# A change to a kernel

A Trainium2 kernel in raw Bass. Each change is traced through the code before it is run; then its result is given, and at the end why.

## The inputs

From the reference program:

~~~python
kernel_name = 'mk_cond_seq_d2_seqx_r8_b1f871'
~~~

The reference program's inputs, by name, type and shape:

~~~text
x: float32 [2, 512, 128]
cond_1024: float32 [2, 128]
L0_cond_norm1_w: float32 [128]
L0_cond_film1_w: float32 [128, 256]
L0_cond_film1_b: float32 [256]
L0_cond_q_w: float32 [128, 128]
L0_cond_q_b: float32 [128]
L0_cond_k_w: float32 [128, 128]
L0_cond_k_b: float32 [128]
L0_cond_v_w: float32 [128, 128]
L0_cond_v_b: float32 [128]
L0_cond_proj_w: float32 [128, 128]
L0_cond_proj_b: float32 [128]
L0_cond_norm2_w: float32 [128]
L0_cond_film2_w: float32 [128, 256]
L0_cond_film2_b: float32 [256]
L0_cond_mlp_w1: float32 [128, 512]
L0_cond_mlp_b1: float32 [512]
L0_cond_mlp_w2: float32 [512, 128]
L0_cond_mlp_b2: float32 [128]
L1_cond_W_ada: float32 [128, 128]
L1_cond_b_ada: float32 [128]
L1_cond_ln1_g: float32 [128]
L1_cond_ln1_b: float32 [128]
L1_cond_Wqkv: float32 [3072, 128]
L1_cond_qn_g: float32 [64]
L1_cond_qn_b: float32 [64]
L1_cond_kn_g: float32 [64]
L1_cond_kn_b: float32 [64]
L1_cond_Wout: float32 [128, 1024]
L1_cond_mlp_g: float32 [128]
L1_cond_mlp_b: float32 [128]
L1_cond_Wgate: float32 [8, 128]
L1_cond_fc1s: float32 [8, 512, 128]
L1_cond_b1s: float32 [8, 512]
L1_cond_fc2s: float32 [8, 128, 512]
L1_cond_b2s: float32 [8, 128]
~~~

## The kernel

This version passes the check below. Parts that the changes do not touch are left out, as marked.

~~~python
from contextlib import ExitStack
import concourse.bass as bass
from concourse import mybir
P = 128
F32 = mybir.dt.float32
F32R = mybir.dt.float32r
BF16 = mybir.dt.bfloat16
I32 = mybir.dt.int32
ALU = mybir.AluOpType
ACT = mybir.ActivationFunctionType
AX = mybir.AxisListType.X
BYTES = {F32: 4, F32R: 4, BF16: 2, I32: 4}
ROWS = {}
for _name, _n in (("cond", 2), ("norm1_w", 1), ("film1_b", 2), ("q_b", 1), ("k_b", 1), ("norm2_w", 1),
                  ("film2_b", 2), ("mlp_b1", 4), ("b_ada", 1), ("ln1_g", 1), ("ln1_b", 1), ("kq_g", 1),
                  ("kq_b", 1), ("mlp_g", 1), ("mlp_b", 1), ("b1s", 32)):
    ROWS[_name] = (sum(n for _, n in ROWS.values()), _n)
NROWS = sum(n for _, n in ROWS.values())
def wait(eng, semaphore, value):
    if isinstance(value, int) and value <= 0:
        return
    eng.wait_ge(semaphore, value)
def spread(ap, shape):
    return ap.unsqueeze(len(shape) - 1).to_broadcast(shape)
def film_attention_then_expert_choice(
# ... lines 26 to 29 left out
    B, N, D = x.shape
    TOK = B * N
    TC = TOK // P
    NC = N // P
    HD = qn_g.shape[0]
    H = Wqkv.shape[0] // 3 // HD
    WC = Wqkv.shape[0] // P
    KC = H * HD // P
    HID = mlp_w1.shape[1]
    HC = HID // P
    E, DD, _ = fc1s.shape
    CAP = TOK // E
    DC = DD // P
    UNITS = H * B
    PER = 4
    STEPS = UNITS // PER
    EPS0, EPS1 = 1e-6, 1e-5
    BITS = 30
    DIGIT = 3
    CANDS = (1 << DIGIT) - 1
    DIGITS = BITS // DIGIT
    NOWHERE = 255.0
    assert D == P and CAP == P and B == 2 and NC == 4 and HD == 64 and HC == DC == 4 and E == 8
    ctx = ExitStack()
    with ctx:
        class Area:
            def __init__(self, start):
                self.at = start
            def __call__(self, name, shape, dt=F32):
                size = BYTES[dt]
                for n in shape[1:]:
                    size *= n
                t = nc.alloc_sbuf_tensor_at(name, shape, dt, offset=self.at)
                self.at += (size + 31) // 32 * 32
                return t
        def sem(name):
            return ctx.enter_context(nc.semaphore(name))
        bank = [ctx.enter_context(nc.psum_tensor(f"bank{i}", [P, 512], F32)) for i in range(6)]
        pair = ctx.enter_context(nc.psum_tensor("pair", [P, 2, 512], F32))
        bank += [pair[:, 0, :], pair[:, 1, :]]
        keep = Area((nc.sbuf_base + 31) // 32 * 32)
        ident = keep("ident", [P, P])
        ones_bf = keep("ones_bf", [P, P], BF16)
        before_bf = keep("before_bf", [P, P], BF16)
        iota_row = keep("iota_row", [P, P])
        minus_half = keep("minus_half", [P, TC])
        rows = keep("rows", [NROWS, P])
        cols = keep("cols", [P, NROWS])
        affine = keep("affine", [P, 3, 2, B])
        silu = keep("silu", [P, 3, B])
        b2_all = keep("b2_all", [P, E, D])
        x_blk = keep("x_blk", [P, TC, D])
        x_att = keep("x_att", [P, TC, D])
# ... lines 83 to 93 left out
        x_in = early("x_in", [P, TC, D])
# ... lines 95 to 110 left out
        film1 = early("film1", [P, 2 * D])
        film2 = early("film2", [P, 2 * D])
        wq0 = early("wq0", [P, D])
        wk0 = early("wk0", [P, D])
        wv0 = early("wv0", [P, D])
        wp0 = early("wp0", [P, D])
        w10 = early("w10", [P, HID])
        w20 = early("w20", [P, HC, D])
        wada = early("wada", [P, D])
        wada_T = early("wada_T", [P, D])
# ... lines 121 to 181 left out
        cand = moe("cand", [P, CANDS, E], I32)
        next_offset = moe("next_offset", [P, CANDS, E], I32)
        hit = moe("hit", [P, CANDS, E])
        next_base = moe("next_base", [P, CANDS, E], I32)
        offset = moe("offset", [P, 2, CANDS, E])
        w_slot = moe("w_slot", [P, E])
        rows_in, films_in, wada_in, x_loaded, qkvo_in, bcast_in, mlp_in, wqkv_in, wout_in, fc_in = (
            sem(n) for n in ("rows_in", "films_in", "wada_in", "x_loaded", "qkvo_in", "bcast_in", "mlp_in",
                             "wqkv_in", "wout_in", "fc_in"))
        consts = sem("consts")
        act_step, dve_step, pool_step = sem("act_step"), sem("dve_step"), sem("pool_step")
        cols_T, cols_ready, cond_exp, silu_ready, ada_T, ada_copied, ada_done, affine_ready = (
            sem(n) for n in ("cols_T", "cols_ready", "cond_exp", "silu_ready", "ada_T",
                             "ada_copied", "ada_done", "affine_ready"))
        norm_in, norm_sq, norm_ss, norm_rstd, norm_done, norm_T, h_act, h_dve, h_split = (
            sem(n) for n in ("norm_in", "norm_sq", "norm_ss", "norm_rstd", "norm_done", "norm_T",
                             "h_act", "h_dve", "h_split"))
        xpb_ready, xmb_ready = sem("xpb_ready"), sem("xmb_ready")
        qkv0_done, q0_ready, k0_ready, v0_ready = (
            sem(n) for n in ("qkv0_done", "q0_ready", "k0_ready", "v0_ready"))
# ... lines 202 to 233 left out
        fc1_done, gelu_done, fc2_done, y_ready, sum_done, final_ready, stored = (
            sem(n) for n in ("fc1_done", "gelu_done", "fc2_done", "y_ready", "sum_done", "final_ready",
                             "stored"))
        def col(name, i=0):
            return cols[:, ROWS[name][0] + i:ROWS[name][0] + i + 1]
        as_row = lambda v: v.rearrange("(a d) -> a d", d=P)
        row_loads = [(rows[ROWS[name][0]:ROWS[name][0] + ROWS[name][1], :], src) for name, src in (
            ("cond", cond), ("norm1_w", as_row(norm1_w)), ("film1_b", as_row(film1_b)), ("q_b", as_row(q_b)),
            ("k_b", as_row(k_b)), ("norm2_w", as_row(norm2_w)), ("film2_b", as_row(film2_b)),
            ("mlp_b1", as_row(mlp_b1)), ("b_ada", as_row(b_ada)), ("ln1_g", as_row(ln1_g)),
            ("ln1_b", as_row(ln1_b)), ("mlp_g", as_row(mlp_g)), ("mlp_b", as_row(mlp_b)),
            ("b1s", b1s.rearrange("e (a d) -> (e a) d", d=P)))]
        for name, halves in (("kq_g", (kn_g, qn_g)), ("kq_b", (kn_b, qn_b))):
            r = ROWS[name][0]
            for half, v in enumerate(halves):
                row_loads.append((rows[r:r + 1, half * HD:half * HD + HD], v.rearrange("(a d) -> a d", a=1)))
        block = ctx.enter_context(nc.Block())
        @block.sync
        def _(sp):
            for dst, src in row_loads[0::2]:
                sp.dma_start(dst, src).then_inc(rows_in, 16)
            sp.dma_start(film1[:, :], film1_w).then_inc(films_in, 16)
            sp.dma_start(film2[:, :], film2_w).then_inc(films_in, 16)
            sp.dma_start(wada[:, :], W_ada).then_inc(wada_in, 16)
            for t, src in ((wq0, q_w), (wk0, k_w), (wv0, v_w), (wp0, proj_w)):
                sp.dma_start(t[:, :], src).then_inc(qkvo_in, 16)
            for t, src in ((vb0, v_b), (pb0, proj_b), (mb0, mlp_b2)):
                sp.dma_start(t[:, :], src.rearrange("(a d) -> a d", a=1).to_broadcast([P, D]))\
                  .then_inc(bcast_in, 16)
            sp.dma_start(w10[:, :], mlp_w1).then_inc(mlp_in, 16)
            sp.dma_start(w20[:, :, :], mlp_w2.rearrange("(c p) d -> p c d", p=P)).then_inc(mlp_in, 16)
            sp.dma_start(o_all[:, 0, :], Wout).then_inc(wout_in, 16)
            sp.dma_start(wgate[:, :], Wgate).then_inc(wout_in, 16)
            sp.dma_start(b2_all[:, :, :], b2s.unsqueeze(0).to_broadcast([P, E, D])).then_inc(fc_in, 16)
            sp.wait_ge(qkv_done, 1)
            sp.wait_ge(h_split, 2)
            sp.wait_ge(w_split, 1)
            sp.dma_start(fc1_raw[:, :, :, :], fc1s.rearrange("e (c p) d -> p e c d", p=P)).then_inc(fc_in, 16)
            sp.dma_start(fc2_raw[:, :, :], fc2s.rearrange("e d h -> d e h")).then_inc(fc_in, 16)
            for half in range(2):
                sp.wait_ge(final_ready, half + 1)
                sp.dma_start(out[half].rearrange("(c p) d -> p c d", p=P),
                             final[:, half * NC:half * NC + NC, :]).then_inc(stored, 16)
            sp.wait_ge(stored, 32)
        @block.gpsimd
        def _(pool):
            steps = [0]
            def link(ins):
                steps[0] += 1
                ins.then_inc(pool_step, 1)
                pool.wait_ge(pool_step, steps[0])
# ... lines 285 to 291 left out
            pool.iota(iota_row[:, :], [[1, P]], base=0, channel_multiplier=0,
                      allow_small_or_imprecise_dtypes=True).then_inc(consts, 1)
            pool.memset(v_s[:, :, :, HD:HD + 1], 1.0).then_inc(consts, 1)
            pool.wait_ge(consts, 2)
            def norm_scale(k, b, eps):
                pool.wait_ge(norm_ss, 2 * k + b + 1)
                at = slice(b * NC, b * NC + NC)
                link(pool.tensor_scalar(meansq[:, at], sumsq[:, at], 1.0 / D, eps, ALU.mult, ALU.add))
                pool.tensor_tensor(rstd[:, at], meansq[:, at], minus_half[:, at], ALU.pow).then_inc(norm_rstd, 1)
            norm_scale(0, 0, EPS0)
            norm_scale(0, 1, EPS0)
            pool.wait_ge(x_loaded, 16)
            pool.wait_ge(bcast_in, 48)
            pool.wait_ge(norm_done, 2)
            bias = lambda t: t[:, :].unsqueeze(1).to_broadcast([P, TC, D])
            pool.tensor_tensor(x_in[:, :, :], x_in[:, :, :], bias(pb0), ALU.add).then_inc(xpb_ready, 1)
            norm_scale(1, 0, EPS0)
            norm_scale(1, 1, EPS0)
# ... lines 310 to 321 left out
            def unit_scale(u):
                wait(pool, ss_done, u + 1)
                wait(pool, normed, u)
                wait(pool, lows_done, u)
                pool.tensor_tensor(qk_rstd[:, :, :].rearrange("p c t -> p (c t)"),
                                   qk_ms[:, :, :].rearrange("p c t -> p (c t)"),
                                   minus_half[:, 0:2 * NC], ALU.pow).then_inc(rstd_done, 1)
            def unit_low(u, slot):
                wait(pool, highs_done, u + 1)
                wait(pool, split_done, u - 1)
                wait(pool, scores_done, 4 * u - 4)
                pool.tensor_tensor(lows[:, slot, :], kq32[:, :], k_s[:, slot, :].bitcast(F32),
                                   ALU.subtract).then_inc(lows_done, 1)
            def body(i, last=False):
                for j in range(PER):
                    u = i * PER + j
                    if not (last and j == PER - 1):
                        unit_low(u + 1, (j + 1) % 2)
                    if not (last and j >= PER - 2):
                        unit_scale(u + 2)
# ... lines 342 to 361 left out
                    last = pool.tensor_scalar(onehot[:, c, e, :], iota_row[:, :], slot_of[:, c, e:e + 1], None,
                                              ALU.is_equal)
                last.then_inc(hot_pool, 1)
        @block.scalar
        def _(act):
            act.dma_start(x_in[:, :, :], x.rearrange("b (c p) d -> p (b c) d", p=P)).then_inc(x_loaded, 16)
            for dst, src in row_loads[1::2]:
                act.dma_start(dst, src).then_inc(rows_in, 16)
            act.dma_start(wqkv_raw[:, :, :], Wqkv.rearrange("(c p) d -> p c d", p=P)).then_inc(wqkv_in, 16)
            act.wait_ge(x_loaded, 16)
            def square(src, b):
                act.activation(sq0[:, b * NC:b * NC + NC, :], src[:, b * NC:b * NC + NC, :], ACT.Square)\
                   .then_inc(norm_sq, 1)
            square(x_in, 0)
            square(x_in, 1)
            act.wait_ge(cols_ready, 1)
            act.activation(silu[:, 0, :], cols[:, 0:B], ACT.Exp, scale=-1.0).then_inc(cond_exp, 1)
            def into_h(k):
                act.wait_ge(norm_T, 2 * k + 1)
                if k == 0:
                    act.wait_ge(affine_ready, 1)
                act.activation(h_T[:, 0:N], bank[1][:, :], ACT.Identity, bias=affine[:, k, 1, 0:1],
                               scale=affine[:, k, 0, 0:1]).then_inc(h_act, 1)
            into_h(0)
            for b in range(B):
                act.wait_ge(qkv0_done, 3 * b + 2)
                act.activation(kT0[:, b * N:b * N + N], bank[5 + b][:, :], ACT.Identity, bias=col("k_b"))\
                   .then_inc(k0_ready, 1)
            def turned0(g):
                act.wait_ge(pT0_done, g + 1)
                wait(act, o0_done, g - 1)
                act.activation(pT0[:, g % 2, :, :].rearrange("p c n -> p (c n)"), bank[3 + g % 2][:, :],
                               ACT.Copy).then_inc(pT0_copied, 1)
# ... lines 395 to 421 left out
            for n in range(B * HC):
                b, c = n // HC, n % HC
                act.wait_ge(u0_done, n + 1)
                act.activation(u0[:, c, b * N:b * N + N], bank[3 + n % 2][:, :], ACT.Gelu,
                               bias=col("mlp_b1", c)).then_inc(gelu0_done, 1)
            act.wait_ge(consts, 2)
            act.activation(table_call[:, 0:1], minus_half[:, 0:1], ACT.Exp)
# ... lines 429 to 434 left out
            def unit_in(u, j):
                wait(act, qkv_done, u + 1)
                wait(act, sq_summed, u)
                act.activation(qk_sq[:, :, :, :].rearrange("p c t d -> p c (t d)"), qkv[:, :, 0:2 * HD],
                               ACT.Square).then_inc(sq_done, 1)
                wait(act, pv_done, 4 * u - 12)
                act.activation(v_s[:, j % PER, :, 0:HD], qkv[:, :, 2 * HD:3 * HD], ACT.Copy)\
                   .then_inc(v_copied, 1)
            def unit_affine(u):
                wait(act, kqT_done, u + 1)
                wait(act, lows_done, u)
                act.activation(kq32[:, :], bank[5][:, :], ACT.Identity, bias=col("kq_b"), scale=col("kq_g"))\
                   .then_inc(kq_affine, 1)
            def chunk_exp(g, c):
                wait(act, max_done, g + 1)
                wait(act, probsT_done, g - 1)
                act.activation(probs[:, c % 2, :], bank[c % 2][:, :], ACT.Exp, bias=negmax[:, c:c + 1])\
                   .then_inc(exp_done, 1)
            def copy_probs(g, c):
                wait(act, probsT_done, g + 1)
                wait(act, pv_done, g - 1)
                act.activation(probs_T[:, c % 2, :, :].rearrange("p c n -> p (c n)"), bank[2 + c % 2][:, :],
                               ACT.Copy).then_inc(probs_copied, 1)
            def body(i, first=False, last=False):
                for j in range(PER):
                    u = i * PER + j
                    for c in range(NC):
                        g = u * NC + c
                        if c == 0 and not (last and j == PER - 1):
                            unit_affine(u + 1)
                        if c == 1 and not (last and j >= PER - 2):
                            unit_in(u + 2, j + 2)
                        if not (first and j == 0 and c < 2):
                            copy_probs(g - 2, c)
                        chunk_exp(g, c)
# ... lines 470 to 490 left out
            for n in range(2 * E):
                act.wait_ge(fcT_done, n + 1)
                dst = fc1_T[:, n, :] if n < E else fc2_T[:, n - E, :, :].rearrange("p c d -> p (c d)")
                act.activation(dst, bank[1 + n % 4][:, :], ACT.Copy).then_inc(fcT_copied, 1)
            for c in range(TC):
                for q in range(2):
# ... lines 497 to 500 left out
                    if c == TC - 1:
                        act.wait_ge(xg_done, q + 1)
                        act.activation(xg[:, 4 * q:4 * q + 4, :].rearrange("p e n -> p (e n)"),
                                       bank[1 + q][:, :], ACT.Identity, bias=col("mlp_b"),
                                       scale=col("mlp_g")).then_inc(xg_ready, 1)
            for e in range(E):
                act.wait_ge(fc1_done, e + 1)
# ... lines 508 to 515 left out
        def _(dve):
            steps = [0]
            def link(ins):
                steps[0] += 1
                ins.then_inc(dve_step, 1)
                dve.wait_ge(dve_step, steps[0])
            def sum_squares(k, b):
                dve.wait_ge(norm_sq, 2 * k + b + 1)
                at = slice(b * NC, b * NC + NC)
                dve.tensor_reduce(sumsq[:, at], sq0[:, at, :], AX, ALU.add).then_inc(norm_ss, 1)
            def scaled(k, b, src):
                dve.wait_ge(norm_rstd, 2 * k + b + 1)
                at = slice(b * NC, b * NC + NC)
                dve.tensor_tensor(xn[:, at, :], src[:, at, :], spread(rstd[:, at], [P, NC, D]), ALU.mult)\
                   .then_inc(norm_done, 1)
            def into_h(k):
                dve.wait_ge(norm_T, 2 * k + 2)
                dve.tensor_scalar(h_T[:, N:TOK], bank[2][:, :], affine[:, k, 0, 1:2], affine[:, k, 1, 1:2],
                                  ALU.mult, ALU.add).then_inc(h_dve, 1)
            sum_squares(0, 0)
            sum_squares(0, 1)
            dve.wait_ge(cols_T, 1)
            link(dve.tensor_copy(cols[:, :], bank[0][:, 0:NROWS]))
            r = ROWS["kq_g"][0]
            dve.tensor_scalar(cols[HD:P, r:r + 2], cols[HD:P, r:r + 2], float(HD) ** -0.5, None, ALU.mult)\
               .then_inc(cols_ready, 1)
            dve.wait_ge(ada_T, 1)
            dve.tensor_copy(wada_T[:, :], bank[3][:, 0:P]).then_inc(ada_copied, 1)
            dve.wait_ge(cond_exp, 1)
            link(dve.tensor_scalar(silu[:, 0, :], silu[:, 0, :], 1.0, None, ALU.add))
            link(dve.reciprocal(silu[:, 1, :], silu[:, 0, :]))
            dve.tensor_tensor(silu[:, 2, :], silu[:, 1, :], cols[:, 0:B], ALU.mult).then_inc(silu_ready, 1)
            scaled(0, 0, x_in)
            scaled(0, 1, x_in)
            dve.wait_ge(ada_done, 1)
            for k, (fb, w) in enumerate((("film1_b", "norm1_w"), ("film2_b", "norm2_w"))):
                film = bank[4][:, 4 * k:4 * k + 4]
                link(dve.tensor_scalar(affine[:, k, 0, :], film[:, 0:B], col(fb), 1.0, ALU.add, ALU.add))
                dve.tensor_scalar(affine[:, k, 0, :], affine[:, k, 0, :], col(w), None, ALU.mult)
                dve.tensor_scalar(affine[:, k, 1, :], film[:, B:2 * B], col(fb, 1), None, ALU.add)
            for b in range(B):
                dve.tensor_copy(affine[:, 2, 0, b:b + 1], col("ln1_g"))
            link(dve.tensor_scalar(affine[:, 2, 1, :], bank[4][:, 8:8 + B], col("b_ada"), col("ln1_b"),
                                   ALU.add, ALU.add))
            dve.tensor_copy(silu[:, 0, :], silu[:, 2, :]).then_inc(affine_ready, 1)
            into_h(0)
            dve.wait_ge(bcast_in, 48)
            for b in range(B):
                dve.wait_ge(qkv0_done, 3 * b + 1)
                dve.tensor_scalar(qT0[:, b * N:b * N + N], bank[3 + b][:, :], col("q_b"), float(D) ** -0.5,
                                  ALU.add, ALU.mult).then_inc(q0_ready, 1)
                dve.wait_ge(qkv0_done, 3 * b + 3)
                dve.tensor_tensor(v0[:, b * NC:b * NC + NC, :],
                                  bank[(7, 0)[b]][:, :].rearrange("p (c d) -> p c d", d=D),
                                  vb0[:, :].unsqueeze(1).to_broadcast([P, NC, D]), ALU.add).then_inc(v0_ready, 1)
            def attended0(b):
                dve.wait_ge(o0_done, NC * (b + 1))
                dve.tensor_copy(oT0[:, b * N:b * N + N], bank[5 + b][:, :]).then_inc(o0_copied, 1)
            def batch_out0(b):
                dve.wait_ge(proj0_done, b + 1)
                dve.wait_ge(xpb_ready, 1)
                dve.tensor_tensor(x_mid[:, b * NC:b * NC + NC, :], x_in[:, b * NC:b * NC + NC, :],
                                  bank[(7, 0)[b]][:, :].rearrange("p (c d) -> p c d", d=D), ALU.add)\
                   .then_inc(mid_ready, 1)
            for g in range(TC + 1):
# ... lines 581 to 584 left out
                if g:
                    k = g - 1
                    dve.wait_ge(exp0_done, k + 1)
                    link(dve.reciprocal(soft0[:, k, 2:3], soft0[:, k, 1:2]))
                    dve.tensor_scalar(p0[:, k % 2, :], p0[:, k % 2, :], soft0[:, k, 2:3], None, ALU.mult)\
                       .then_inc(p0_ready, 1)
                if g == NC + 2:
                    attended0(0)
                if g == NC + 4:
                    batch_out0(0)
            attended0(1)
            sum_squares(1, 0)
            batch_out0(1)
# ... lines 598 to 602 left out
            link(dve.tensor_reduce(wmean[:, :, :], wqkv_T[:, :, 0:2, :], AX, ALU.add, negate=True))
            dve.tensor_scalar(wmean[:, :, :], wmean[:, :, :], 1.0 / HD, None, ALU.mult).then_inc(w_summed, 1)
            dve.wait_ge(w_centred, 1)
            dve.tensor_copy(w_hi[:, :, :], wqkv_T[:, :, :, :].rearrange("p h t d -> p h (t d)"))\
               .then_inc(w_centred, 1)
            def block_out(b):
                at = slice(b * NC, b * NC + NC)
                dve.wait_ge(y0_done, b + 1)
                dve.wait_ge(xmb_ready, 1)
                link(dve.tensor_tensor(x_blk[:, at, :], x_mid[:, at, :],
                                       bank[(7, 0)[b]][:, :].rearrange("p (c d) -> p c d", d=D), ALU.add))
                link(dve.tensor_reduce(centre[:, at], x_blk[:, at, :], AX, ALU.add, negate=True))
                link(dve.tensor_scalar(centre[:, at], centre[:, at], 1.0 / D, None, ALU.mult))
                dve.tensor_tensor(xn[:, at, :], x_blk[:, at, :], spread(centre[:, at], [P, NC, D]), ALU.add)\
                   .then_inc(norm_in, 1)
            def split_h(b):
                at = slice(b * N, b * N + N)
                dve.wait_ge((h_act, h_dve)[b], 3)
                link(dve.tensor_copy(h_hi[:, at], h_T[:, at]))
                dve.tensor_tensor(h_lo[:, at], h_T[:, at], h_hi[:, at].bitcast(F32), ALU.subtract)\
                   .then_inc(h_split, 1)
# ... lines 624 to 630 left out
            def unit_ss(u):
                wait(dve, sq_done, u + 1)
                dve.tensor_reduce(qk_ss[:, :, :], qk_sq[:, :, :, :], AX, ALU.add).then_inc(sq_summed, 1)
                wait(dve, sq_summed, u + 1)
                wait(dve, rstd_done, u)
                dve.tensor_scalar(qk_ms[:, :, :], qk_ss[:, :, :], 1.0 / HD, EPS1, ALU.mult, ALU.add)\
                   .then_inc(ss_done, 1)
            def unit_norm(u, slot):
                wait(dve, rstd_done, u + 1)
                wait(dve, v_copied, u + 1)
                wait(dve, kqT_done, u - 1)
                dve.tensor_tensor(qk_n[:, slot, :, :, :],
                                  qkv[:, :, 0:2 * HD].rearrange("p c (t d) -> p c t d", d=HD),
                                  spread(qk_rstd[:, :, :], [P, NC, 2, HD]), ALU.mult).then_inc(normed, 1)
            def unit_high(u, slot):
                wait(dve, kq_affine, u + 1)
                wait(dve, scores_done, 4 * u - 4)
                dve.tensor_copy(k_s[:, slot, :], kq32[:, :]).then_inc(highs_done, 1)
                wait(dve, highs_done, u + 1)
                dve.tensor_copy(q_s[0:HD, slot, :], k_s[HD:P, slot, :].bitcast(F32)).then_inc(q_hi_moved, 1)
            def unit_low(u, slot):
                wait(dve, lows_done, u + 1)
                dve.tensor_copy(q_s[HD:P, slot, :], lows[HD:P, slot, :].bitcast(F32))
                wait(dve, q_hi_moved, u + 1)
                dve.tensor_copy(k_s[HD:P, slot, :], k_s[0:HD, slot, :].bitcast(F32)).then_inc(split_done, 1)
            def chunk_max(g, s):
                wait(dve, scores_done, g + 1)
                dve.tensor_reduce(negmax[:, s:s + 1], bank[s % 2][:, :], AX, ALU.max, negate=True)\
                   .then_inc(max_done, 1)
            def unit_out(u, j, head):
                o = bank[4][:, 0:NC * (HD + 1)].rearrange("p (c w) -> p c w", c=NC)
                wait(dve, pv_done, 4 * u + 4)
                dve.reciprocal(o_rec[:, :], o[:, :, HD]).then_inc(o_rec_done, 1)
                wait(dve, o_rec_done, u + 1)
                b = j % B
                dve.tensor_tensor(o_all[:, b * NC:b * NC + NC, bass.ds(head * HD, HD)], o[:, :, 0:HD],
                                  spread(o_rec[:, :], [P, NC, HD]), ALU.mult).then_inc(o_normed, 1)
            def body(i, first=False, last=False):
                for j in range(PER):
# ... lines 670 to 727 left out
            for c in range(CANDS):
                start = (c + 1) << (BITS - DIGIT)
                dve.memset(offset[:, 0, c, :], float(start)).then_inc(digit_step, 1)
                dve.memset(cand[:, c, :], start).then_inc(digit_step, 1)
            dve.memset(thr[:, :], 0).then_inc(digit_step, 1)
            counts = bank[0][:, 0:CANDS * E].rearrange("p (c e) -> p c e", e=E)
            INITS, OPS = 1 + 2 * CANDS, 7
            def settle(n, slot):
# ... lines 736 to 743 left out
                dve.tensor_scalar(next_offset[:, :, :], offset[:, slot, :, :], 1.0 / (1 << DIGIT), None,
                                  ALU.mult).then_inc(digit_step, 1)
                dve.tensor_scalar(offset[:, 1 - slot, :, :], offset[:, slot, :, :], 1.0 / (1 << DIGIT), None,
                                  ALU.mult).then_inc(digit_step, 1)
                dve.wait_ge(digit_step, done + 1)
                dve.tensor_tensor(next_base[:, :, :], next_offset[:, :, :],
# ... lines 750 to 752 left out
                dve.scalar_tensor_tensor(out=hit[:, :, :], in0=counts, scalar=CAP - 0.5,
                                         in1=offset[:, slot, 0:1, :].to_broadcast([P, CANDS, E]),
                                         op0=ALU.is_ge, op1=ALU.mult).then_inc(digit_step, 1)
                dve.wait_ge(digit_step, done + 4)
                with nc.allow_low_precision(reason="whole numbers, at most 7 times a power of two"):
# ... lines 758 to 781 left out
            link(dve.scalar_tensor_tensor(out=slot_of[:, :, :].rearrange("p c e -> p (c e)"),
                                          in0=bank[0][:, 128:128 + TC * E], scalar=-NOWHERE,
                                          in1=taken[:, :, :].rearrange("p c e -> p (c e)"),
                                          op0=ALU.add, op1=ALU.mult))
            dve.tensor_scalar(slot_of[:, :, :], slot_of[:, :, :], NOWHERE, None, ALU.add).then_inc(slots_ready, 1)
            dve.wait_ge(slots_ready, 1)
            for c in range(TC // 4 * 3):
# ... lines 789 to 806 left out
            for half in range(2):
                dve.wait_ge(sumT_done, half + 1)
                dve.tensor_tensor(final[:, half * NC:half * NC + NC, :], x_att[:, half * NC:half * NC + NC, :],
                                  bank[1 + half][:, :].rearrange("p (c d) -> p c d", d=D), ALU.add)\
                   .then_inc(final_ready, 1)
        @block.tensor
        def _(pe):
            def turn4(dst, srcs):
                for n, s in enumerate(srcs):
                    last = pe.transpose(dst[:, n * P:n * P + P], s, ident[:, :])
                return last
            pe.wait_ge(consts, 1)
            pe.wait_ge(rows_in, 16 * len(row_loads))
            pe.transpose(bank[0][:, 0:NROWS], rows[:, :], ident[0:NROWS, 0:NROWS]).then_inc(cols_T, 1)
            pe.wait_ge(wada_in, 16)
            pe.transpose(bank[3][:, 0:P], wada[:, :], ident[:, :]).then_inc(ada_T, 1)
            pe.wait_ge(cols_ready, 1)
            pe.wait_ge(films_in, 32)
            for k, w in enumerate((film1, film2)):
                for part in range(2):
                    at = 4 * k + 2 * part
                    last = pe.matmul(bank[4][:, at:at + B], w[:, part * D:part * D + D], cols[:, 0:B],
                                     start=True, stop=True)
            pe.wait_ge(ada_copied, 1)
            pe.wait_ge(silu_ready, 1)
            pe.matmul(bank[4][:, 8:8 + B], wada_T[:, :], silu[:, 2, :], start=True, stop=True)\
              .then_inc(ada_done, 1)
            def turn_norm(k, b):
                pe.wait_ge(norm_done, 2 * k + b + 1)
                turn4(bank[1 + b], [xn[:, b * NC + c, :] for c in range(NC)]).then_inc(norm_T, 1)
            turn_norm(0, 0)
            turn_norm(0, 1)
            pe.wait_ge(qkvo_in, 64)
            pe.wait_ge(h_act, 1)
            for b in range(B):
                hb = h_T[:, b * N:b * N + N]
                if b == 1:
                    pe.wait_ge(h_dve, 1)
                pe.matmul(bank[3 + b][:, :], wq0[:, :], hb, start=True, stop=True).then_inc(qkv0_done, 1)
                pe.matmul(bank[5 + b][:, :], wk0[:, :], hb, start=True, stop=True).then_inc(qkv0_done, 1)
                for c in range(NC):
                    last = pe.matmul(bank[(7, 0)[b]][:, c * D:c * D + D],
# ... lines 849 to 851 left out
            def scores0(g):
                b = g // NC
                pe.wait_ge(q0_ready, b + 1)
                pe.wait_ge(k0_ready, b + 1)
                wait(pe, exp0_done, g - 1)
                pe.matmul(bank[1 + g % 2][:, :], qT0[:, g * P:g * P + P], kT0[:, b * N:b * N + N],
                          start=True, stop=True).then_inc(s0_done, 1)
            def turn0(g):
                pe.wait_ge(p0_ready, g + 1)
                if g < 2:
                    pe.wait_ge(q0_ready, 2)
                wait(pe, pT0_copied, g - 1)
                turn4(bank[3 + g % 2], [p0[:, g % 2, c * P:c * P + P] for c in range(NC)]).then_inc(pT0_done, 1)
            def mix0(g):
                b, n = g // NC, g % NC
                pe.wait_ge(pT0_copied, g + 1)
                pe.wait_ge(v0_ready, b + 1)
                for c in range(NC):
                    last = pe.matmul(bank[5 + b][:, n * P:n * P + P], v0[:, b * NC + c, :],
                                     pT0[:, g % 2, c, :], start=(c == 0), stop=(c == NC - 1))
                last.then_inc(o0_done, 1)
            def proj0(b):
                pe.wait_ge(o0_copied, b + 1)
                for c in range(NC):
                    last = pe.matmul(bank[(7, 0)[b]][:, c * D:c * D + D],
                                     oT0[:, (b * NC + c) * P:(b * NC + c + 1) * P], wp0[:, :],
                                     start=True, stop=True)
                last.then_inc(proj0_done, 1)
            for g in range(TC + 3):
                if g < TC:
                    scores0(g)
                if 2 <= g < TC + 2:
                    turn0(g - 2)
                if g >= 3:
                    mix0(g - 3)
                if g == NC + 3:
                    proj0(0)
            proj0(1)
            pe.wait_ge(wqkv_in, 16)
            pe.wait_ge(wout_in, 32)
            pe.wait_ge(o0_copied, 2)
            pe.wait_ge(mid_ready, 1)
            for n in range(WC // 4 + KC // 4):
                wait(pe, wT_copied, n - 1)
                src = [wqkv_raw[:, 4 * n + c, :] for c in range(4)] if n < WC // 4 else \
                    [o_all[:, 0, (4 * (n - WC // 4) + c) * P:(4 * (n - WC // 4) + c + 1) * P] for c in range(4)]
                turn4(bank[6 + n % 2], src).then_inc(wT_done, 1)
            pe.wait_ge(wT_copied, WC // 4 + KC // 4)
            pe.transpose(bank[6][:, 0:E], wgate[:, :], ident[0:E, 0:E]).then_inc(wT_done, 1)
            turn_norm(1, 0)
            turn_norm(1, 1)
            pe.wait_ge(mlp_in, 32)
            pe.wait_ge(h_act, 2)
            def up0(n):
                b, c = n // HC, n % HC
                if n == HC:
                    pe.wait_ge(h_dve, 2)
                wait(pe, gelu0_done, n - 1)
                pe.matmul(bank[3 + n % 2][:, :], w10[:, c * P:c * P + P], h_T[:, b * N:b * N + N],
                          start=True, stop=True).then_inc(u0_done, 1)
            def down0(b):
                pe.wait_ge(gelu0_done, HC * (b + 1))
                pe.wait_ge(wT_copied, WC // 4 + KC // 4)
                pe.wait_ge(mid_ready, 2)
                for c in range(NC):
                    for k in range(HC):
                        last = pe.matmul(bank[(7, 0)[b]][:, c * D:c * D + D],
                                         u0[:, k, (b * NC + c) * P:(b * NC + c + 1) * P], w20[:, k, :],
                                         start=(k == 0), stop=(k == HC - 1))
                last.then_inc(y0_done, 1)
# ... lines 922 to 932 left out
            def project(u, b, head):
                wait(pe, normed, u)
                wait(pe, v_copied, u)
                for c in range(NC):
                    at = (b * NC + c) * P
                    for n, (h_part, w_part) in enumerate(((h_hi, w_hi), (h_hi, w_lo), (h_lo, w_hi))):
                        last = pe.matmul(qkv[:, c, 0:3 * HD], h_part[:, at:at + P],
                                         w_part[:, bass.ds(head, 1), :].rearrange("p h w -> p (h w)"),
                                         start=(n == 0), stop=(n == 2))
                last.then_inc(qkv_done, 1)
            def turn_unit(u, slot):
                wait(pe, normed, u + 1)
                wait(pe, kq_affine, u)
                turn4(bank[5], [qk_n[:, slot, c, :, :].rearrange("p t d -> p (t d)") for c in range(NC)])\
                    .then_inc(kqT_done, 1)
            def scores(g, u, c, slot):
                if c == 0:
                    wait(pe, split_done, u + 1)
                wait(pe, exp_done, g - 1)
                at = slice(c * P, c * P + P)
                pe.matmul(bank[c % 2][:, :], q_s[:, slot, at], k_s[:, slot, :], start=True, stop=False)
                pe.matmul(bank[c % 2][:, :], q_s[0:HD, slot, at], lows[0:HD, slot, :], start=False, stop=True)\
                  .then_inc(scores_done, 1)
            def turn_probs(g, c):
                wait(pe, exp_done, g + 1)
                wait(pe, probs_copied, g - 1)
                turn4(bank[2 + c % 2], [probs[:, c % 2, k * P:k * P + P] for k in range(NC)])\
                    .then_inc(probsT_done, 1)
            def mix(g, u, c, slot):
                wait(pe, probs_copied, g + 1)
                if c == 0:
                    wait(pe, v_copied, u + 1)
                    wait(pe, o_normed, u)
                for k in range(NC):
                    last = pe.matmul(bank[4][:, c * (HD + 1):(c + 1) * (HD + 1)], probs_T[:, c % 2, k, :],
                                     v_s[:, slot, k, :], start=(k == 0), stop=(k == NC - 1))
                last.then_inc(pv_done, 1)
# ... lines 970 to 993 left out
            G = UNITS * NC
# ... lines 995 to 999 left out
            def turn_out(t):
                if t < 2:
                    pe.wait_ge(o_normed, UNITS)
                else:
                    pe.wait_ge(oT_act, t - 1)
                    pe.wait_ge(oT_dve, t - 1)
                for half in range(2):
                    turn4(bank[2 * (t % 2) + half],
                          [o_all[:, t, (4 * half + c) * P:(4 * half + c + 1) * P] for c in range(4)])\
                        .then_inc(oT_done, 1)
# ... lines 1010 to 1030 left out
            def turn_experts(n):
                wait(pe, fcT_copied, n - 3)
                src = [fc1_raw[:, n, c, :] for c in range(4)] if n < E else \
                    [fc2_raw[:, n - E, c * P:c * P + P] for c in range(4)]
                turn4(bank[1 + n % 4], src).then_inc(fcT_done, 1)
# ... lines 1036 to 1047 left out
            def before(at, mask, done):
                flat = lambda lo, hi: bank[0][:, at + lo * E:at + hi * E]
                pe.matmul(flat(0, TC), before_bf[:, :], mask[:, :, :].rearrange("p c e -> p (c e)"),
                          start=True, stop=False, skip_group_check=True)
                for c in range(TC - 1):
                    last = pe.matmul(flat(c + 1, TC).rearrange("p (c e) -> p c e", e=E), ones_bf[:, :],
                                     mask[:, c, :].unsqueeze(1).to_broadcast([P, TC - 1 - c, E]),
                                     start=False, stop=(c == TC - 2), skip_group_check=True)
                last.then_inc(done, 1)
# ... lines 1057 to 1083 left out
            def slot_weights(e):
                wait(pe, wslot_ready, e)
                for c in range(TC):
                    last = pe.matmul(bank[0][:, 256 + 2 * e:258 + 2 * e], onehot[:, c, e, :], gate_r[:, c, e, :],
                                     start=(c == 0), stop=(c == TC - 1))
                last.then_inc(wslot_done, 1)
            def up(e):
                if e < 2:
                    pe.wait_ge(xg_ready, 2)
                wait(pe, gelu_done, e - 1)
                for c in range(DC):
                    last = pe.matmul(bank[1 + e % 2][:, c * CAP:c * CAP + CAP], fc1_T[:, e, c * P:c * P + P],
                                     xg[:, e, :], start=True, stop=True)
                last.then_inc(fc1_done, 1)
            def down(e):
                pe.wait_ge(gelu_done, e + 1)
                wait(pe, y_ready, e - 1)
                for c in range(DC):
                    last = pe.matmul(bank[3 + e % 2][:, 0:D], ug[:, e % 2, c, :], fc2_T[:, e, c, :],
                                     start=(c == 0), stop=(c == DC - 1))
                last.then_inc(fc2_done, 1)
            def scatter(e):
                if e == 0:
                    pe.wait_ge(hotT_copied, 2 * TC)
                pe.wait_ge(y_ready, e + 1)
                for b, dst in enumerate((bank[7], bank[5])):
                    for n, part in enumerate((y_hi, y_lo)):
                        last = pe.matmul(dst[:, :], part[:, e, :], onehot_T[:, e, b * N:b * N + N],
                                         start=(e == 0 and n == 0), stop=(e == E - 1 and n == 1))
                    if e == E - 1:
                        last.then_inc(sum_done, 1)
# ... lines 1115 to 1129 left out
_INS = ['x', 'cond_1024'] + ['L0_cond_' + n for n in (
# ... lines 1131 to 1134 left out
def kernel(**inputs):
# ... lines 1136 to 1140 left out
    for name in _INS:
        a = np.ascontiguousarray(inputs[name])
        arrays[f"in_{name}_dram"] = a
        args.append(nc.dram_tensor(f"in_{name}_dram", a.shape, mybir.dt.from_np(a.dtype),
                                   kind="ExternalInput").ap())
    args.append(nc.dram_tensor("out_dram", inputs["x"].shape, F32, kind="ExternalOutput").ap())
# ... lines 1147 to 1150 left out
~~~

## The check

Each version is built for the chip and then run in the instruction-level simulator with its race detector on. The run must end, and the outputs must be finite and agree with the reference within bounds. A version can fail by a data race, a semaphore race, a deadlock, NaN or inf, wrong values, a read of memory that it has not written, or a refusal by the build. The simulator fills memory that was never written with NaN and refuses most reads of bytes that still belong to an earlier tile.

## Change 1, to the kernel above

~~~diff
--- before.py
+++ after.py
@@ -16,6 +16,7 @@
                   ("kq_b", 1), ("mlp_g", 1), ("mlp_b", 1), ("b1s", 32)):
     ROWS[_name] = (sum(n for _, n in ROWS.values()), _n)
 NROWS = sum(n for _, n in ROWS.values())
+EARLY = ROWS["norm2_w"][0]
 def wait(eng, semaphore, value):
     if isinstance(value, int) and value <= 0:
         return
@@ -73,7 +74,8 @@
         before_bf = keep("before_bf", [P, P], BF16)
         iota_row = keep("iota_row", [P, P])
         minus_half = keep("minus_half", [P, TC])
-        rows = keep("rows", [NROWS, P])
+        early_rows = keep("early_rows", [EARLY, P])
+        late_rows = keep("late_rows", [NROWS - EARLY, P])
         cols = keep("cols", [P, NROWS])
         affine = keep("affine", [P, 3, 2, B])
         silu = keep("silu", [P, 3, B])
@@ -185,14 +187,15 @@
         next_base = moe("next_base", [P, CANDS, E], I32)
         offset = moe("offset", [P, 2, CANDS, E])
         w_slot = moe("w_slot", [P, E])
-        rows_in, films_in, wada_in, x_loaded, qkvo_in, bcast_in, mlp_in, wqkv_in, wout_in, fc_in = (
-            sem(n) for n in ("rows_in", "films_in", "wada_in", "x_loaded", "qkvo_in", "bcast_in", "mlp_in",
+        early_in, late_in, film1_in, film2_in, wada_in, x_loaded, qkv_in, bcast_in, mlp_in, wqkv_in, wout_in, fc_in = (
+            sem(n) for n in ("early_in", "late_in", "film1_in", "film2_in", "wada_in", "x_loaded", "qkv_in", "bcast_in", "mlp_in",
                              "wqkv_in", "wout_in", "fc_in"))
+        proj_in = sem("proj_in")
         consts = sem("consts")
         act_step, dve_step, pool_step = sem("act_step"), sem("dve_step"), sem("pool_step")
-        cols_T, cols_ready, cond_exp, silu_ready, ada_T, ada_copied, ada_done, affine_ready = (
-            sem(n) for n in ("cols_T", "cols_ready", "cond_exp", "silu_ready", "ada_T",
-                             "ada_copied", "ada_done", "affine_ready"))
+        cols_T, cols_ready, cond_exp, silu_ready, film1_done, ada_done, affine_ready = (
+            sem(n) for n in ("cols_T", "cols_ready", "cond_exp", "silu_ready", "film1_done",
+                             "ada_done", "affine_ready"))
         norm_in, norm_sq, norm_ss, norm_rstd, norm_done, norm_T, h_act, h_dve, h_split = (
             sem(n) for n in ("norm_in", "norm_sq", "norm_ss", "norm_rstd", "norm_done", "norm_T",
                              "h_act", "h_dve", "h_split"))
@@ -237,29 +240,35 @@
         def col(name, i=0):
             return cols[:, ROWS[name][0] + i:ROWS[name][0] + i + 1]
         as_row = lambda v: v.rearrange("(a d) -> a d", d=P)
-        row_loads = [(rows[ROWS[name][0]:ROWS[name][0] + ROWS[name][1], :], src) for name, src in (
+        late_at = lambda name: ROWS[name][0] - EARLY
+        early_loads = [(early_rows[ROWS[name][0]:ROWS[name][0] + ROWS[name][1], :], src) for name, src in (
             ("cond", cond), ("norm1_w", as_row(norm1_w)), ("film1_b", as_row(film1_b)), ("q_b", as_row(q_b)),
-            ("k_b", as_row(k_b)), ("norm2_w", as_row(norm2_w)), ("film2_b", as_row(film2_b)),
+            ("k_b", as_row(k_b)))]
+        late_loads = [(late_rows[late_at(name):late_at(name) + ROWS[name][1], :], src) for name, src in (
+            ("norm2_w", as_row(norm2_w)), ("film2_b", as_row(film2_b)),
             ("mlp_b1", as_row(mlp_b1)), ("b_ada", as_row(b_ada)), ("ln1_g", as_row(ln1_g)),
             ("ln1_b", as_row(ln1_b)), ("mlp_g", as_row(mlp_g)), ("mlp_b", as_row(mlp_b)),
             ("b1s", b1s.rearrange("e (a d) -> (e a) d", d=P)))]
         for name, halves in (("kq_g", (kn_g, qn_g)), ("kq_b", (kn_b, qn_b))):
-            r = ROWS[name][0]
+            r = late_at(name)
             for half, v in enumerate(halves):
-                row_loads.append((rows[r:r + 1, half * HD:half * HD + HD], v.rearrange("(a d) -> a d", a=1)))
+                late_loads.append((late_rows[r:r + 1, half * HD:half * HD + HD], v.rearrange("(a d) -> a d", a=1)))
         block = ctx.enter_context(nc.Block())
         @block.sync
         def _(sp):
-            for dst, src in row_loads[0::2]:
-                sp.dma_start(dst, src).then_inc(rows_in, 16)
-            sp.dma_start(film1[:, :], film1_w).then_inc(films_in, 16)
-            sp.dma_start(film2[:, :], film2_w).then_inc(films_in, 16)
-            sp.dma_start(wada[:, :], W_ada).then_inc(wada_in, 16)
-            for t, src in ((wq0, q_w), (wk0, k_w), (wv0, v_w), (wp0, proj_w)):
-                sp.dma_start(t[:, :], src).then_inc(qkvo_in, 16)
+            for dst, src in early_loads:
+                sp.dma_start(dst, src).then_inc(early_in, 16)
+            sp.dma_start(film1[:, :], film1_w).then_inc(film1_in, 16)
+            for t, src in ((wq0, q_w), (wk0, k_w), (wv0, v_w)):
+                sp.dma_start(t[:, :], src).then_inc(qkv_in, 16)
             for t, src in ((vb0, v_b), (pb0, proj_b), (mb0, mlp_b2)):
                 sp.dma_start(t[:, :], src.rearrange("(a d) -> a d", a=1).to_broadcast([P, D]))\
                   .then_inc(bcast_in, 16)
+            sp.dma_start(wada[:, :], W_ada).then_inc(wada_in, 16)
+            for dst, src in late_loads:
+                sp.dma_start(dst, src).then_inc(late_in, 16)
+            sp.dma_start(film2[:, :], film2_w).then_inc(film2_in, 16)
+            sp.dma_start(wp0[:, :], proj_w).then_inc(proj_in, 16)
             sp.dma_start(w10[:, :], mlp_w1).then_inc(mlp_in, 16)
             sp.dma_start(w20[:, :, :], mlp_w2.rearrange("(c p) d -> p c d", p=P)).then_inc(mlp_in, 16)
             sp.dma_start(o_all[:, 0, :], Wout).then_inc(wout_in, 16)
@@ -365,8 +374,6 @@
         @block.scalar
         def _(act):
             act.dma_start(x_in[:, :, :], x.rearrange("b (c p) d -> p (b c) d", p=P)).then_inc(x_loaded, 16)
-            for dst, src in row_loads[1::2]:
-                act.dma_start(dst, src).then_inc(rows_in, 16)
             act.dma_start(wqkv_raw[:, :, :], Wqkv.rearrange("(c p) d -> p c d", p=P)).then_inc(wqkv_in, 16)
             act.wait_ge(x_loaded, 16)
             def square(src, b):
@@ -378,8 +385,8 @@
             act.activation(silu[:, 0, :], cols[:, 0:B], ACT.Exp, scale=-1.0).then_inc(cond_exp, 1)
             def into_h(k):
                 act.wait_ge(norm_T, 2 * k + 1)
-                if k == 0:
-                    act.wait_ge(affine_ready, 1)
+                if k < 2:
+                    act.wait_ge(affine_ready, k + 1)
                 act.activation(h_T[:, 0:N], bank[1][:, :], ACT.Identity, bias=affine[:, k, 1, 0:1],
                                scale=affine[:, k, 0, 0:1]).then_inc(h_act, 1)
             into_h(0)
@@ -535,29 +542,34 @@
             sum_squares(0, 0)
             sum_squares(0, 1)
             dve.wait_ge(cols_T, 1)
-            link(dve.tensor_copy(cols[:, :], bank[0][:, 0:NROWS]))
-            r = ROWS["kq_g"][0]
-            dve.tensor_scalar(cols[HD:P, r:r + 2], cols[HD:P, r:r + 2], float(HD) ** -0.5, None, ALU.mult)\
-               .then_inc(cols_ready, 1)
-            dve.wait_ge(ada_T, 1)
-            dve.tensor_copy(wada_T[:, :], bank[3][:, 0:P]).then_inc(ada_copied, 1)
+            dve.tensor_copy(cols[:, 0:EARLY], bank[0][:, 0:EARLY]).then_inc(cols_ready, 1)
             dve.wait_ge(cond_exp, 1)
             link(dve.tensor_scalar(silu[:, 0, :], silu[:, 0, :], 1.0, None, ALU.add))
             link(dve.reciprocal(silu[:, 1, :], silu[:, 0, :]))
             dve.tensor_tensor(silu[:, 2, :], silu[:, 1, :], cols[:, 0:B], ALU.mult).then_inc(silu_ready, 1)
             scaled(0, 0, x_in)
-            scaled(0, 1, x_in)
-            dve.wait_ge(ada_done, 1)
-            for k, (fb, w) in enumerate((("film1_b", "norm1_w"), ("film2_b", "norm2_w"))):
-                film = bank[4][:, 4 * k:4 * k + 4]
+            def film_affine(k, film, fb, w):
                 link(dve.tensor_scalar(affine[:, k, 0, :], film[:, 0:B], col(fb), 1.0, ALU.add, ALU.add))
                 dve.tensor_scalar(affine[:, k, 0, :], affine[:, k, 0, :], col(w), None, ALU.mult)
-                dve.tensor_scalar(affine[:, k, 1, :], film[:, B:2 * B], col(fb, 1), None, ALU.add)
-            for b in range(B):
-                dve.tensor_copy(affine[:, 2, 0, b:b + 1], col("ln1_g"))
-            link(dve.tensor_scalar(affine[:, 2, 1, :], bank[4][:, 8:8 + B], col("b_ada"), col("ln1_b"),
-                                   ALU.add, ALU.add))
+                link(dve.tensor_scalar(affine[:, k, 1, :], film[:, B:2 * B], col(fb, 1), None, ALU.add))
+            dve.wait_ge(film1_done, 1)
+            film_affine(0, bank[4], "film1_b", "norm1_w")
             dve.tensor_copy(silu[:, 0, :], silu[:, 2, :]).then_inc(affine_ready, 1)
+            scaled(0, 1, x_in)
+            def late_cols():
+                dve.wait_ge(cols_T, 2)
+                link(dve.tensor_copy(cols[:, EARLY:NROWS], bank[0][:, 0:NROWS - EARLY]))
+                r = ROWS["kq_g"][0]
+                dve.tensor_scalar(cols[HD:P, r:r + 2], cols[HD:P, r:r + 2], float(HD) ** -0.5, None, ALU.mult)
+                dve.tensor_copy(wada_T[:, :], bank[0][:, P:2 * P]).then_inc(cols_ready, 1)
+            def late_affine():
+                dve.wait_ge(ada_done, 1)
+                film_affine(1, bank[0], "film2_b", "norm2_w")
+                for b in range(B):
+                    dve.tensor_copy(affine[:, 2, 0, b:b + 1], col("ln1_g"))
+                link(dve.tensor_scalar(affine[:, 2, 1, :], bank[0][:, 8:8 + B], col("b_ada"), col("ln1_b"),
+                                       ALU.add, ALU.add))
+                dve.tensor_copy(silu[:, 1, :], silu[:, 2, :]).then_inc(affine_ready, 1)
             into_h(0)
             dve.wait_ge(bcast_in, 48)
             for b in range(B):
@@ -588,6 +600,10 @@
                     link(dve.reciprocal(soft0[:, k, 2:3], soft0[:, k, 1:2]))
                     dve.tensor_scalar(p0[:, k % 2, :], p0[:, k % 2, :], soft0[:, k, 2:3], None, ALU.mult)\
                        .then_inc(p0_ready, 1)
+                if g == 2:
+                    late_cols()
+                if g == 4:
+                    late_affine()
                 if g == NC + 2:
                     attended0(0)
                 if g == NC + 4:
@@ -816,27 +832,37 @@
                     last = pe.transpose(dst[:, n * P:n * P + P], s, ident[:, :])
                 return last
             pe.wait_ge(consts, 1)
-            pe.wait_ge(rows_in, 16 * len(row_loads))
-            pe.transpose(bank[0][:, 0:NROWS], rows[:, :], ident[0:NROWS, 0:NROWS]).then_inc(cols_T, 1)
-            pe.wait_ge(wada_in, 16)
-            pe.transpose(bank[3][:, 0:P], wada[:, :], ident[:, :]).then_inc(ada_T, 1)
+            pe.wait_ge(early_in, 16 * len(early_loads))
+            pe.transpose(bank[0][:, 0:EARLY], early_rows[:, :], ident[0:EARLY, 0:EARLY]).then_inc(cols_T, 1)
             pe.wait_ge(cols_ready, 1)
-            pe.wait_ge(films_in, 32)
-            for k, w in enumerate((film1, film2)):
+            pe.wait_ge(film1_in, 16)
+            def film_products(dst, w):
                 for part in range(2):
-                    at = 4 * k + 2 * part
-                    last = pe.matmul(bank[4][:, at:at + B], w[:, part * D:part * D + D], cols[:, 0:B],
-                                     start=True, stop=True)
-            pe.wait_ge(ada_copied, 1)
-            pe.wait_ge(silu_ready, 1)
-            pe.matmul(bank[4][:, 8:8 + B], wada_T[:, :], silu[:, 2, :], start=True, stop=True)\
-              .then_inc(ada_done, 1)
+                    last = pe.matmul(dst[:, B * part:B * part + B], w[:, part * D:part * D + D],
+                                     cols[:, 0:B], start=True, stop=True)
+                return last
+            film_products(bank[4], film1).then_inc(film1_done, 1)
+            def late_turns():
+                pe.wait_ge(late_in, 16 * len(late_loads))
+                pe.wait_ge(wada_in, 16)
+                pe.wait_ge(v0_ready, 2)
+                pe.transpose(bank[0][:, 0:NROWS - EARLY], late_rows[:, :],
+                             ident[0:NROWS - EARLY, 0:NROWS - EARLY])
+                pe.transpose(bank[0][:, P:2 * P], wada[:, :], ident[:, :]).then_inc(cols_T, 1)
+            def late_products():
+                pe.wait_ge(cols_ready, 2)
+                pe.wait_ge(film2_in, 16)
+                pe.wait_ge(silu_ready, 1)
+                film_products(bank[0], film2)
+                pe.matmul(bank[0][:, 8:8 + B], wada_T[:, :], silu[:, 2, :], start=True, stop=True)\
+                  .then_inc(ada_done, 1)
             def turn_norm(k, b):
                 pe.wait_ge(norm_done, 2 * k + b + 1)
                 turn4(bank[1 + b], [xn[:, b * NC + c, :] for c in range(NC)]).then_inc(norm_T, 1)
             turn_norm(0, 0)
             turn_norm(0, 1)
-            pe.wait_ge(qkvo_in, 64)
+            pe.wait_ge(qkv_in, 48)
+            pe.wait_ge(affine_ready, 1)
             pe.wait_ge(h_act, 1)
             for b in range(B):
                 hb = h_T[:, b * N:b * N + N]
@@ -872,6 +898,8 @@
                 last.then_inc(o0_done, 1)
             def proj0(b):
                 pe.wait_ge(o0_copied, b + 1)
+                pe.wait_ge(proj_in, 16)
+                pe.wait_ge(affine_ready, 2)
                 for c in range(NC):
                     last = pe.matmul(bank[(7, 0)[b]][:, c * D:c * D + D],
                                      oT0[:, (b * NC + c) * P:(b * NC + c + 1) * P], wp0[:, :],
@@ -884,6 +912,10 @@
                     turn0(g - 2)
                 if g >= 3:
                     mix0(g - 3)
+                if g == 1:
+                    late_turns()
+                if g == 3:
+                    late_products()
                 if g == NC + 3:
                     proj0(0)
             proj0(1)
~~~

### Trace

1. Hunks in order.
 - `EARLY` is new.
 - `rows` [53,128] becomes `early_rows` and `late_rows` in `keep`.
 - Load semaphores split: `early_in`/`late_in`, `film1_in`/`film2_in`, `qkv_in`/`proj_in`. `ada_T` and `ada_copied` go, `film1_done` comes.
 - Row lists split. SP issues all of them, with `wada`, late rows, `film2` and `wp0` later. ACT loses its row loads.
 - ACT `into_h(k)` waits `affine_ready` at k+1 for k<2.
 - DVE copies 7 columns early. The first affine comes before `scaled(0, 1)`. `late_cols` runs at g==2, `late_affine` at g==4.
 - PE early transpose goes to bank 0 and film1 products to bank 4. `late_turns` runs at g==1, `late_products` at g==3, both in bank 0. `proj0` gains two waits.

2. Row arithmetic. Starts are cond 0, norm1_w 2, film1_b 3, q_b 5, k_b 6, norm2_w 7, film2_b 8, mlp_b1 10, b_ada 14, ln1_g 15, ln1_b 16, kq_g 17, kq_b 18, mlp_g 19, mlp_b 20, b1s 21 to 52. So EARLY=7 and NROWS=53. The early loads fill rows 0 to 6. Late positions are 0, 1-2, 3-6, 7, 8, 9, then kq at 10 and 11 in two halves of 64, then 12, 13 and 14-45. All 46 rows are written. The transposes use `ident[0:7,0:7]` and `ident[0:46,0:46]`, both matching their inputs' partition counts, and both tiles start at partition 0.

3. Do the DMA waits cover every load? `early_in` gets 5 increments of 16 and the wait is 16*5. `late_in` gets 9+4=13 and the wait is 208. `qkv_in` gets three and the wait is 48. `wada_in`, `film1_in`, `film2_in` and `proj_in` each have one load and a wait of 16. Every shared semaphore is waited at its full total, so the Trainium skill's warning (DMA page) about partial counts filled by other DMAs does not apply. `wp0` is read only in `proj0`, after `proj_in`.

4. Space and semaphores. `keep` grows by one 512-byte row per partition. The total cannot be formed from the printed lines, and the growth is small. Net new semaphores: +1 rows, +1 films, +1 `proj_in`, +1 `film1_done`, -2 ada, so two more.

5. Start-up on DVE. `tensor_copy(cols[:, 0:EARLY], ...)` increments `cols_ready` with no `link`. Is `cols[:, 0:B]` read stale in the silu product? DVE first does `wait_ge(cond_exp, 1)`, and ACT issues that activation after `cols_ready` 1, so the copy has completed. The silu links also lie between. `col("film1_b")` and the others are read later still.

6. `silu[:, 2, :]` is written with only `silu_ready` and is read by the DVE copy that raises `affine_ready`. Previously `ada_done` stood between. Now `film_affine(0)` holds two `link` waits on DVE instructions later than the product. ScalarE, VectorE and GpSimd queues are strict FIFO by the Trainium skill (PSUM page), so a linked later instruction's completion covers the product. Slot 0's older readers are linked too.

7. Affine 0: the add is linked, the in-place multiply is not, and the shift tensor_scalar after it is linked. The copy then increments `affine_ready` to 1. DVE's own `into_h(0)` reads `affine[:, 0, 0, 1:2]`: the multiply precedes the linked shift. ACT reads it after `affine_ready` 1. Both are closed by that link and that increment.

8. Start-up cycle check. PE needs `cols_ready` 1 and then `film1_in`, writes bank 4 and raises `film1_done`. DVE before that needs `cond_exp` (ACT, from `cols_ready`) and `norm_rstd` 1 (pool, from `norm_ss`, already raised). DVE's affine then needs only `film1_done`. `scaled(0, 1)` raises `norm_done` to 2 for PE's `turn_norm(0, 1)`, and DVE reaches `into_h(0)` after that. ACT's `into_h(0)` needs `norm_T` 1 and `affine_ready` 1. No edge returns.

9. Bank 4 reuse: b=1's q product writes bank 4. PE has `wait_ge(affine_ready, 1)`, which follows both DVE reads of bank 4. Bank 0 at b=1 takes v0 after `cols_ready` 1, when the early copy has finished. Bank 3 no longer holds the ada transpose, so it has no leftover reader.

10. `late_turns` at PE g==1: bank 0 last held v0 of b=1, read by DVE before `v0_ready` 2, which PE waits for. Transpose outputs are columns 0:46 and 128:256 in one 512-word bank. `cols_T` reaches 2 on the second. PE matmuls complete in program order, so one increment covers both. DVE reads only after `cols_T` 2.

11. `late_cols`: the linked copy fills cols 7:53, then the kq scaling of cols 17:19 on partitions 64:128 reads linked data, then `wada_T` is copied from bank 0 and `cols_ready` reaches 2. Does the disjoint write race with readers of q_b (5) or k_b (6)? No column overlap. PE overwrites bank 0 in `late_products` only after `cols_ready` 2, when both PSUM reads are finished.

12. `late_products`: film2 goes to columns 0:2 and 2:4, ada to 8:10. Each has start=True. By the Trainium skill's PSUM page this clears written bits over the bank but not data, and none of the three accumulates, so nothing is lost. `silu[:, 2, :]` is covered by `silu_ready`, `wada_T` by `cols_ready` 2. `ada_done` sits on the last matmul.

13. Loop by hand. DVE's score part is partly left out.
 - PE g=1: scores0(1), then late turns. These need `v0_ready` 2, raised before DVE's loop, where every qkv product was already issued.
 - PE g=2: scores0(2) and turn0(0), needing `p0_ready` 1 from DVE g=1.
 - DVE g=2: `p0_ready` reaches 2, then `cols_T` 2, already issued at PE g=1.
 - PE g=3: scores0(3), turn0(1) on `p0_ready` 2, mix0(0), then `cols_ready` 2 from DVE g=2.
 - DVE g=3 needs scores0(3), issued before late products.
 - DVE g=4 needs scores0(4) and `ada_done`. PE reaches scores0(4) after late products, and it waits `exp0_done` 3.
 - PE g=7: proj0(0) needs `affine_ready` 2 from DVE g=4 and `o0_copied` 1 from DVE g=6. DVE g=6 waits `o0_done` 4, from mix0(3) at PE g=6.
 No wait points forward in a cycle.

14. `late_affine`: `col("film2_b")` and `col("norm2_w")` come from the linked copy. The final copy to `silu[:, 1, :]` increments `affine_ready` to 2 after the linked b_ada line, so bank 0 reads have finished. proj0(1) writes bank 0 after the same threshold. mix0 uses banks 5 and 6, turn0 3 and 4, scores 1 and 2, so bank 0 is otherwise idle.

15. Late consumers. ACT's `into_h(1)` waits `affine_ready` 2, which covers mlp_b1, kq and mlp columns. Its call is in left-out lines, before the printed gelu loop by order of use. DVE's `into_h(1)` reads affine 1, whose multiply precedes a link. `affine[:, 2]` is settled before the last link and increment.

16. Removed waits: `ada_T`, `ada_copied`, `qkvo_in` and `rows_in` have no printed users left. `film2` and `wada` are now read during attention; their overlap with other early tiles is left out.

17. Forecast: nothing found fails. The riskiest new access is the reuse of bank 0 between v0 and proj0(1), closed by `pe.wait_ge(v0_ready, 2)`, `pe.wait_ge(cols_ready, 2)` and `pe.wait_ge(affine_ready, 2)`. Remaining doubt lies in unseen aliases and lines. The version should pass.

Verdict before the run: it passes the check (chance of passing: 88 in 100).

### Result

The version passed the check.

## Why change 1 passed

A near version failed with a semaphore race:

~~~text
SemaphoreRace: PE (I-2059) waits for semaphore $106 qkvo_in >= 48, which can be met by SP (I-165) (incremented it to 16), SP (I-166) (incremented it to 32), SP (I-167) (incremented it to 48) and also by SP (I-166) (incremented it to 32), SP (I-167) (incremented it to 48), SP (I-186) (incremented it to 64): on hardware the wait may pass after either.
~~~

From that version to this one:

~~~diff
--- before.py
+++ after.py
@@ -188,7 +188,8 @@
         offset = moe("offset", [P, 2, CANDS, E])
         w_slot = moe("w_slot", [P, E])
-        early_in, late_in, film1_in, film2_in, wada_in, x_loaded, qkvo_in, bcast_in, mlp_in, wqkv_in, wout_in, fc_in = (
-            sem(n) for n in ("early_in", "late_in", "film1_in", "film2_in", "wada_in", "x_loaded", "qkvo_in", "bcast_in", "mlp_in",
+        early_in, late_in, film1_in, film2_in, wada_in, x_loaded, qkv_in, bcast_in, mlp_in, wqkv_in, wout_in, fc_in = (
+            sem(n) for n in ("early_in", "late_in", "film1_in", "film2_in", "wada_in", "x_loaded", "qkv_in", "bcast_in", "mlp_in",
                              "wqkv_in", "wout_in", "fc_in"))
+        proj_in = sem("proj_in")
         consts = sem("consts")
         act_step, dve_step, pool_step = sem("act_step"), sem("dve_step"), sem("pool_step")
@@ -260,5 +261,5 @@
             sp.dma_start(film1[:, :], film1_w).then_inc(film1_in, 16)
             for t, src in ((wq0, q_w), (wk0, k_w), (wv0, v_w)):
-                sp.dma_start(t[:, :], src).then_inc(qkvo_in, 16)
+                sp.dma_start(t[:, :], src).then_inc(qkv_in, 16)
             for t, src in ((vb0, v_b), (pb0, proj_b), (mb0, mlp_b2)):
                 sp.dma_start(t[:, :], src.rearrange("(a d) -> a d", a=1).to_broadcast([P, D]))\
@@ -268,5 +269,5 @@
                 sp.dma_start(dst, src).then_inc(late_in, 16)
             sp.dma_start(film2[:, :], film2_w).then_inc(film2_in, 16)
-            sp.dma_start(wp0[:, :], proj_w).then_inc(qkvo_in, 16)
+            sp.dma_start(wp0[:, :], proj_w).then_inc(proj_in, 16)
             sp.dma_start(w10[:, :], mlp_w1).then_inc(mlp_in, 16)
             sp.dma_start(w20[:, :, :], mlp_w2.rearrange("(c p) d -> p c d", p=P)).then_inc(mlp_in, 16)
@@ -861,5 +862,5 @@
             turn_norm(0, 0)
             turn_norm(0, 1)
-            pe.wait_ge(qkvo_in, 48)
+            pe.wait_ge(qkv_in, 48)
             pe.wait_ge(affine_ready, 1)
             pe.wait_ge(h_act, 1)
@@ -898,5 +899,5 @@
             def proj0(b):
                 pe.wait_ge(o0_copied, b + 1)
-                pe.wait_ge(qkvo_in, 64)
+                pe.wait_ge(proj_in, 16)
                 pe.wait_ge(affine_ready, 2)
                 for c in range(NC):
~~~

The place most easily broken is the split of the weight loads. `wq0`, `wk0` and `wv0` are needed at once and `wp0` only later, and all four are DMAs that SP issues without waiting between them.

In the near version all four incremented `qkvo_in`, and PE waited for 48 of a possible 64. The message names the consequence: the wait can be met by I-165, I-166 and I-167, or by I-166, I-167 and I-186. I-186 is the increment to 64, so it is the `wp0` load, the fourth that SP issues on `qkvo_in`, and I-165 is the `wq0` load, the first. The wait could therefore pass before the first load has landed.

The deciding rule is in the message. The Trainium skill's DMA page agrees for the chip: DMAs in flight on one semaphore can fill each other's counts, because engines finish independently.

In this version `.then_inc(qkv_in, 16)` covers exactly three loads and `pe.wait_ge(qkv_in, 48)` is their full total. `wp0` has `proj_in`, with one load and `pe.wait_ge(proj_in, 16)`. The original kernel was safe because it waited for all 64 of `qkvo_in`.

The other splits follow the same rule: `early_in` 5×16=80, `late_in` 13×16=208, and 16 each for `film1_in` and `film2_in`. Bank 0's reuse is held by `pe.wait_ge(v0_ready, 2)`, `pe.wait_ge(cols_ready, 2)` and `pe.wait_ge(affine_ready, 2)`. No chip run of either version is shown.

The trace in hindsight. The forecast was right. Step 3 decided it: it recounted each split DMA semaphore and `wada_in` against its wait and found each of those waits equal to the full total, the property that the near version lacked. Steps 9 to 14 closed the bank 0 and bank 4 reuse and the wait order.

Step 13 rested partly on DVE's left-out score lines. Step 15 placed ACT's second `into_h` by order of use, and step 16 left open whether early tiles such as `film2` and `wada` overlap others. Step 4 could not form the space total. The pass settles these doubts for the build and the simulator only.

To carry over. When loads that shared one DMA semaphore are split so that some are awaited earlier, check that each wait counts every DMA on that semaphore that is ordered neither after the wait nor after the DMAs that the wait counts. A wait that leaves such a DMA out can be met by its increments.
